# A change to a kernel

A Trainium2 kernel in raw Bass. Each change is traced through the code before it is run; then its result is given, and at the end why.

## The inputs

From the reference program:

~~~python
kernel_name = 'mk_xattn_seq_d2_seqx_r8_9a1179'
~~~

The reference program's inputs, by name, type and shape:

~~~text
x: float32 [4, 256, 256]
ctx_1024: float32 [4, 1601, 128]
mask_BxS2_bk0: bool [4, 1601]
L0_xattn_ln_q_g: float32 [256]
L0_xattn_ln_q_b: float32 [256]
L0_xattn_Wq: float32 [256, 1024]
L0_xattn_Wkv: float32 [128, 2048]
L0_xattn_Wo: float32 [1024, 256]
L0_xattn_attn_gate: float32 [1]
L0_xattn_ln_ff_g: float32 [256]
L0_xattn_ln_ff_b: float32 [256]
L0_xattn_W1: float32 [256, 1024]
L0_xattn_W2: float32 [1024, 256]
L0_xattn_ff_gate: float32 [1]
L1_xattn_W_mem: float32 [256, 128]
L1_xattn_W_gate: float32 [256, 512]
L1_xattn_b_gate: float32 [256]
L1_xattn_norm_w: float32 [256]
~~~

## The kernel

This version passes the check below. Parts that the changes do not touch are left out, as marked.

~~~python
import concourse.bass as bass
from concourse import mybir
from contextlib import ExitStack
F32 = mybir.dt.float32
F32R = mybir.dt.float32r
U8 = mybir.dt.uint8
ACT = mybir.ActivationFunctionType
ALU = mybir.AluOpType
AX = mybir.AxisListType
P = 128
BIG = 2.0 ** 100
RECIPROCAL_PARTS = 4
PAIRS = 8
KEY_GROUPS = 7
SCORE_STEPS = 8
AHEAD = {"S": PAIRS, "M": PAIRS, "N": PAIRS, "R": PAIRS, "K": PAIRS, "L": PAIRS, "U": PAIRS, "A": PAIRS, "D": PAIRS, "E": PAIRS,
         "F": PAIRS, "V": PAIRS // 2, "G": PAIRS // 2, "O": 1, "H": 1, "T": 1, "B": 1, "C": 1, "Y": 1, "P": 1, "X": 1, "Z": 1,
         "W": 1, "I": 1, "J": 1, "Q": PAIRS // 2}
FULL_EXTRAS = {2: "G.3 Q.3", 3: "T.1.0 T.1.1 T.1.2", 4: "T.1.3 T.1.4", 5: "W.1", 6: "G.4 Q.4", 7: "G.5 Q.5", 9: "O.0 H.0 G.6 Q.6"}
COLUMN_EXTRAS = {2: "B.1 J.1", 3: "X.1", 4: "Z.1 C.1 Y.1.0 Y.1.1 Y.1.2 Y.1.3", 5: "P.1.0 P.1.1 P.1.2 P.1.3", 7: "I.1.0 I.1.1"}
LAST_EXTRAS = {("A", 2): "s.0", ("A", 3): "s.1", ("A", 4): "s.2", ("A", 5): "n.0 n.1 n.2", ("F", 5): "z.0 z.1",
               ("R", 7): "w.0 h.0.0", ("S", 7, 6): "h.0.1 g.0.0 g.0.1", ("A", 7): "h.1.0",
               ("D", 7): "z.2 g.1.0 h.1.1 g.1.1"}
def items(words):
    return [(w[0],) + tuple(int(n) for n in w.split(".")[1:]) for w in words.split()]
def row_phase(j):
    out = [("M", j + 1, 0), ("S", j, 0), ("M", j + 1, 1)]
    for g in range(1, KEY_GROUPS):
        out += [("M", j + 1, g + 1), ("S", j, g)]
    return out
def full_phase(j):
    units = range(4) if j % 2 == 0 else range(4, KEY_GROUPS)
    n = j // 2 + 1
    out = [("N", j + 1)] + items(FULL_EXTRAS.get(j, ""))
    for c in range(4):
        out += [("K", j + 2, c), ("L", j + 2, c), ("E", j - 1, c)]
        if c < len(units):
            out.append(("V", n, units[c]))
    return out + [("F", j - 1), ("R", j + 1)]
def column_phase(j):
    return [("U", j)] + items(COLUMN_EXTRAS.get(j, "")) + [("A", j), ("D", j)]
def body_order():
    return [i for j in range(2, PAIRS + 2) for i in row_phase(j) + full_phase(j) + column_phase(j)]
def first_order(body):
    ahead = [i for i in body if i[1] >= AHEAD[i[0]]]
    early = items("""X.1 B.1 T.1.0 T.1.1 T.1.2 T.1.3 Z.1 T.1.4 W.1 J.1 C.1 Y.1.0 Y.1.1 P.1.0 Y.1.2 P.1.1 Y.1.3 P.1.2 P.1.3 G.4
                     K.8.0 K.8.1 Q.4 L.8.0 M.8.0 M.8.1 I.1.0 K.8.2 L.8.1 M.8.2 M.8.3 K.8.3 V.4.0 I.1.1 L.8.2 M.8.4 M.8.5 V.4.1
                     L.8.3 V.4.2 M.8.6 M.8.7 V.4.3 K.9.0 K.9.1 K.9.2 N.8 R.8 L.9.0 K.9.3 S.8.0 L.9.1 L.9.2 L.9.3""")
    behind_scores = items("V.4.4 V.4.5 V.4.6 G.5 Q.5")
    others = [i for i in ahead if i not in early + behind_scores]
    cut = others.index(("N", PAIRS + 1)) + 1
    return early + others[:cut] + behind_scores + others[cut:]
def cross_attention_kernel(nc, x, media, media_mask, ln_q_g, ln_q_b, Wq, Wkv, Wo, attn_gate,
                           ln_ff_g, ln_ff_b, W1, W2, ff_gate, W_mem, W_gate, b_gate, norm_w, out):
    BATCH, TOK, DIM = x.shape
    KEYS, MED = media.shape[1:]
    INNER = Wq.shape[1]
    FF = W1.shape[1]
    HD = 64
    QT = TOK // P
    DT = DIM // P
    FT = FF // P
    KT = -(-KEYS // P)
    TAIL = KEYS - (KT - 1) * P
    GROUPS = -(-KT // 2)
    KPAD = KEYS + KEYS % 2
    assert QT == 2 and DT == 2 and MED == P and TOK == 256 and KT % 2 == 1
    CHUNKS = [(0, 402), (402, 802), (802, 1202), (1202, KPAD)]
    NCH = len(CHUNKS)
    REAL_CHUNKS = [(c0, min(c1, KEYS)) for c0, c1 in CHUNKS]
    LN_EPS, RMS_EPS = 1e-5, 1e-6
    Q_SCALE = HD ** -0.5
    L1_SCALE = float(DIM) ** -0.5
    TURN = 3
    TUNITS = -(-KT // TURN)
    NEAR = 4 * HD
    assert (INNER // (2 * HD), GROUPS, NCH * QT, TUNITS) == (PAIRS, KEY_GROUPS, SCORE_STEPS, 5)
    ABANKS = 4
    BODY = body_order()
    FIRST = first_order(BODY)
    LAST = [k for i in BODY if i[1] < AHEAD[i[0]] for k in [i] + items(LAST_EXTRAS.get(i, ""))]
    assert sorted(FIRST) == sorted(i for i in BODY if i[1] >= AHEAD[i[0]])
    USES_BANK = "TWGKVRAOM"
    def side_banks():
        table, n = {}, 0
        for item in BODY:
            if item[0] == "M":
                n += n % 2
            if item[0] in USES_BANK:
                table[item] = n % ABANKS
                n += 2 if item[0] == "M" else 1
        return table
    BANK = side_banks()
    FIRST_BANKS = dict(zip(items("""T.1.0 T.1.1 T.1.2 T.1.3 T.1.4 W.1 G.4 K.8.0 K.8.1 K.8.2 K.8.3 V.4.0 V.4.1 V.4.2 V.4.3
                                    K.9.0 K.9.1 K.9.2 R.8 K.9.3 V.4.4 V.4.5 V.4.6 G.5"""),
                           (0, 1, 2, 3, 0, 1, 2, 3, 0, 1, 2, 3, 0, 1, 3, 0, 1, 2, 3, 0, 0, 2, 1, 3)))
    def bank_of(order, item):
        return FIRST_BANKS.get(item, BANK[item]) if order is FIRST else BANK[item]
    def banks_of(order, item):
        return [bank_of(order, item) + i for i in range(2 if item[0] == "M" else 1)]
    def back(item):
        return (item[0], item[1] - AHEAD[item[0]]) + item[2:]
    def in_score_sets(order, item):
        return order is FIRST and item[0] == "M" and item[1] == PAIRS
    def occupants(order, held):
        table, held = {}, dict(held)
        for item in order:
            if item[0] in USES_BANK and not in_score_sets(order, item):
                table[item] = [held[k] for k in banks_of(order, item) if k in held]
                for k in banks_of(order, item):
                    held[k] = item
        return table, held
    IN_FIRST, held = occupants(FIRST, {})
    held = {k: back(i) for k, i in held.items()}
    IN_BODY, held_after = occupants(BODY, held)
    assert held == {k: back(i) for k, i in held_after.items()}
    IN_LAST, _ = occupants(LAST, held)
    x_v = x.rearrange("b (t p) d -> b p t d", p=P)
    out_v = out.rearrange("b (t p) d -> b p t d", p=P)
    media_full = media[:, 0:(KT - 1) * P, :].rearrange("b (t p) e -> b p t e", p=P)
    media_tail = media[:, (KT - 1) * P:KEYS, :]
    LANES = 2
    assert BATCH % LANES == 0
    with ExitStack() as ctx:
        phase = ExitStack()
        def sb(name, shape, dt=F32):
            return ctx.enter_context(nc.sbuf_tensor(name, shape, dt))
        def ph(name, shape, dt=F32):
            return phase.enter_context(nc.sbuf_tensor(name, shape, dt))
        def sem(name):
            return ctx.enter_context(nc.semaphore(name))
# ... lines 132 to 143 left out
        wv_hi, wv_lo = ph("wv_hi", [P, INNER], F32R), ph("wv_lo", [P, INNER], F32R)
        mt_hi, mt_lo = ph("mt_hi", [MED, KPAD], F32R), ph("mt_lo", [MED, KPAD], F32R)
        mt = ph("mt", [MED, KEYS])
        wq = ph("wq", [P, DT, INNER])
        mask8 = ph("mask8", [P, BATCH, KEYS], U8)
# ... lines 149 to 163 left out
        acc = ph("acc", [P, 2, 2, TOK])
        mx = ph("mx", [P, QT, 2, NCH])
        m4 = ph("m4", [P, QT, 2])
        negl = ph("negl", [P, QT, 2, HD], F32R)
# ... lines 168 to 183 left out
        def lanes(name, shape, dt=F32):
            return [ph(f"{name}{lane}", shape, dt) for lane in range(LANES)]
# ... lines 186 to 205 left out
        psum = ctx.enter_context(nc.psum_tensor("psum", [P, 4096], F32))
# ... lines 207 to 210 left out
        lane_bank = [[lane_psum[lane][:, 512 * i:512 * (i + 1)] for i in range(4)] for lane in range(LANES)]
        assert BANK["A", 6] == 0 and BANK["A", 7] == BANK["R", 7] == 3 and BANK["O", 0] == 2
        turn_psum = [score_set[1][:, 0:512], score_set[1][:, 512:1024], aux[0], aux[1]]
        gate_psum, wctx_psum = score_set[0], aux[0]
# ... lines 215 to 218 left out
        PIECES = [(0, 1024), (1024, 1536), (1536, KEYS)]
        MEDIA_ORDER = [[(0, 0), (0, 1), (0, 2), (1, 0), (1, 1), (1, 2)], [(0, 0), (1, 0), (0, 1), (0, 2), (1, 1), (1, 2)]]
        PER = {"media_in": 32,
               "t_full": TUNITS, "w_full": 1, "g_full": PAIRS // 2, "k_full": NCH * PAIRS, "v_full": GROUPS * PAIRS // 2,
               "m_full": 2 * SCORE_STEPS * PAIRS, "r_full": PAIRS, "s_full": 2 * GROUPS * PAIRS, "ad_full": PAIRS,
               "o_full": 1,
               "k_hi": NCH * PAIRS, "v_in": GROUPS * PAIRS // 2, "q_hi": PAIRS // 2, "zt_in": 1, "nm_in": PAIRS,
               "p_ready": GROUPS * PAIRS, "od_in": PAIRS, "mt_hi": NCH, "part_in": TUNITS,
               "k_lo": NCH * PAIRS, "m_max": SCORE_STEPS * PAIRS, "m4_ready": PAIRS, "negl_ready": PAIRS,
               "q_lo": PAIRS // 2, "mt_in": TUNITS, "rec_ready": RECIPROCAL_PARTS * PAIRS, "ot_ready": PAIRS,
               "x1_ready": 1, "mt_mixed": NCH, "mt_lo": NCH, "inv_ready": 1, "qs_ready": 1, "var_ready": 1, "z_ready": 1,
               "maskrow_ready": 2, "attention_step": 6, "mask_summed": 1,
               "acc_done": (GROUPS - 2) * PAIRS, "acc_folded": PAIRS, "acc_ready": PAIRS, "rstd_ready": 1}
        NAMES = list(PER) + """norms_in norms_psum norms_ready weights_in consts identity kv_hi kv_split
            gates_ready gate_weights_in wg_psum wg_ready wctx_psum wctx_ready late_weights_in ff_var ff_rstd ff_z ff_turned ff_zt ff_hidden ff_gelu ff_out x2_ready x2t_psum x2t_ready gm_psum gm_hi_ready gm_lo_ready x0_in x_in mask0_in media0_in tail_step""".split()
        LANE_NAMES = """media_in media_t_psum media_hi media_lo pad_ready
            l1_scores l1_max l1_exp pt_psum pt_act pt_dve u_psum u_ready gx_psum gx_ready ctx_psum ctx_ready
            gate_ready fused_ready square_ready ssq_ready rms_ready out_ready out_stored""".split()
        S = {n: sem("s_" + n) for n in NAMES}
        S.update({(n, lane): sem(f"s_{n}_{lane}") for n in LANE_NAMES for lane in range(LANES)})
        S.update({(n, part): sem(f"s_{n}_{part}") for n in ("wk_in", "wv_in", "wq_in") for part in range(2)})
        TAIL_STEPS = 3 * LANES
        ROUNDS = BATCH // LANES
        def need(eng, name, it, per, k):
            if it * per + k > 0:
                eng.wait_ge(S[name], it * per + k)
        def upto(eng, name, b, k):
            if b * PER[name] + k > 0:
                eng.wait_ge(S[name], b * PER[name] + k)
        def emptied(eng, b, item):
            kind, n = item[0], item[1]
            if kind == "K":
                upto(eng, "k_lo", b, n * NCH + item[2] + 1)
            elif kind == "V":
                upto(eng, "v_in", b, n * GROUPS + item[2] + 1)
# ... lines 254 to 267 left out
        def split_mm(dst, parts):
            for n, (a, m) in enumerate(parts):
                mm = nc.tensor.matmul(dst, a, m, start=(n == 0), stop=(n == len(parts) - 1))
            return mm
        def hidden_psum(i, half):
            return first_hidden if (i, half) == (0, 0) else score_set[0] if half else score_set[1]
        def rows_of(t):
            return P if t < KT - 1 else TAIL
        def turned(u):
            return u * TURN * P, min((u + 1) * TURN * P, KEYS)
        block = ctx.enter_context(nc.Block())
        @block.sync
        def _(sp):
# ... lines 281 to 284 left out
            wq_v = Wq.rearrange("(t p) n -> p t n", p=P)
            for part, w in enumerate((slice(0, NEAR), slice(NEAR, INNER))):
                sp.dma_start(raw_kv[:, w], Wkv[:, w]).then_inc(S["wk_in", part], 16)
                sp.dma_start(wq[:, :, w], wq_v[:, :, w]).then_inc(S["wq_in", part], 16)
# ... lines 289 to 303 left out
            upto(sp, "g_full", BATCH - 1, PAIRS // 2)
            upto(sp, "k_full", BATCH - 1, PAIRS * NCH)
            upto(sp, "v_full", BATCH - 1, PAIRS // 2 * GROUPS)
            for dst, src in (
# ... lines 308 to 318 left out
            def store(it):
                for lane in range(LANES):
                    for t in range(QT):
                        need(sp, ("out_ready", lane), it, QT, t + 1)
                        sp.dma_start(out_v[it * LANES + lane, :, t, :], ress[lane][:, t, :])\
                            .then_inc(S["out_stored", lane], 16)
# ... lines 325 to 328 left out
                        .then_inc(S["media_in", lane], 16)
                    sp.dma_start(nats[lane][0:TAIL, KT - 1, :], media_tail[it * LANES + lane, :, :])\
                        .then_inc(S["media_in", lane], 16)
                if it:
                    store(it - 1)
            store(ROUNDS - 1)
            for lane in range(LANES):
                sp.wait_ge(S["out_stored", lane], 16 * QT * ROUNDS)
        @block.gpsimd
        def _(pool):
            nc.gpsimd.memset(ident[:, :], 0.0).then_inc(S["identity"], 1)
            pool.wait_ge(S["identity"], 1)
            nc.gpsimd.affine_select(out=ident[:, :], in_=ident[:, :], compare_op=ALU.not_equal, fill=1.0,
                                    base=0, pattern=[[-1, P]], channel_multiplier=1).then_inc(S["identity"], 1)
            nc.gpsimd.memset(mhalf[:, :, :], -0.5).then_inc(S["identity"], 1)
            pool.wait_ge(S["identity"], 3)
            def reciprocal_root(lane, done):
                nc.gpsimd.tensor_tensor(rstd[:, lane, :], var[:, lane, :], mhalf[:, 0, :], ALU.pow).then_inc(S[done], 1)
            def sums(b, next_batch):
                for j in range(PAIRS):
                    n0, a0 = j * GROUPS, j * (GROUPS - 2)
                    upto(pool, "p_ready", b, n0 + 2)
                    upto(pool, "ad_full", b, j)
                    nc.gpsimd.tensor_tensor(acc[:, :, :, :], ring[:, 0, :, :, :], ring[:, 1, :, :, :], ALU.add)\
                        .then_inc(S["acc_done"], 1)
                    for g in range(2, GROUPS - 1):
                        upto(pool, "p_ready", b, n0 + g + 1)
                        upto(pool, "acc_done", b, a0 + g - 1)
                        nc.gpsimd.tensor_tensor(acc[:, :, :, :], acc[:, :, :, :], ring[:, g, :, :, :], ALU.add)\
                            .then_inc(S["acc_done"], 1)
                    if next_batch and j == 3:
                        upto(pool, "var_ready", b, 2)
                        reciprocal_root(0, "rstd_ready")
                    if not next_batch and j == 4:
                        pool.wait_ge(S["ff_var"], BATCH - 1)
                        nc.gpsimd.tensor_tensor(rstd[:, 0:BATCH - 1, :], var[:, 0:BATCH - 1, :], mhalf[:, 0:BATCH - 1, :],
                                                ALU.pow).then_inc(S["ff_rstd"], 1)
            upto(pool, "var_ready", 0, 1)
            reciprocal_root(0, "rstd_ready")
            for n, w in enumerate((slice(0, NEAR), slice(NEAR, INNER))):
                if n:
                    pool.wait_ge(S["mt_lo"], NCH)
                for i, (name, lo, hi) in enumerate((("wk_in", wk_lo, wk_hi), ("wv_in", wv_lo, wv_hi))):
                    raw = raw_kv[:, i * INNER:(i + 1) * INNER]
                    pool.wait_ge(S[name, n], 16)
                    nc.gpsimd.tensor_copy(hi[:, w], raw[:, w]).then_inc(S["kv_hi"], 1)
                    pool.wait_ge(S["kv_hi"], 2 * n + i + 1)
                    nc.gpsimd.tensor_tensor(lo[:, w], raw[:, w], hi[:, w].bitcast(F32), ALU.subtract)\
                        .then_inc(S["kv_split"], 1)
            sums(0, True)
            for b in range(1, BATCH - 1):
                sums(b, True)
            sums(BATCH - 1, False)
            pool.wait_ge(S["ff_var"], BATCH)
            reciprocal_root(BATCH - 1, "ff_rstd")
            for it in range(ROUNDS):
                for lane in range(LANES):
                    need(pool, ("ssq_ready", lane), it, 1, 1)
                    reciprocal_root(lane, ("rms_ready", lane))
        @block.scalar
        def _(act):
            def turned_in(i):
                act.wait_ge(S["ff_turned"], i + 1)
                for t in range(DT):
                    last = nc.scalar.activation(zts[i][:, t, :], turn_psum[i][:, t * TOK:(t + 1) * TOK],
                                                ACT.Identity, scale=norms[:, 2, t:t + 1], bias=norms[:, 3, t:t + 1])
                last.then_inc(S["ff_zt"], 1)
            def gelu(i, half):
                act.wait_ge(S["ff_hidden"], 2 * i + half + 1)
                if half == 0 and i >= LANES:
                    act.wait_ge(S["ff_out"], i - LANES + 1)
                nc.scalar.activation(gts[i % LANES][:, 4 * half:4 * half + 4, :],
                                     hidden_psum(i, half).rearrange("p (c q) -> p c q", c=4), ACT.Gelu)\
                    .then_inc(S["ff_gelu"], 1)
            def x2_turned(i):
                act.wait_ge(S["x2t_psum"], i + 1)
                nc.scalar.copy(zts[i][:, :, :], x2t_bank[i].rearrange("p (t q) -> p t q", t=DT))\
                    .then_inc(S["x2t_ready"], 1)
            def memory_hi(i):
                act.wait_ge(S["gm_psum"], i + 1)
                nc.scalar.activation(gms_hi[i % LANES][:, :], gm_bank[i][:, 0:TOK], ACT.Copy, scale=L1_SCALE)\
                    .then_inc(S["gm_hi_ready"], 1)
            def tanh(it, lane):
                for t in range(QT):
                    need(act, ("ctx_ready", lane), it, QT, t + 1)
                    nc.scalar.activation(gate_s[lane][:, t, :], gate_s[lane][:, t, :],
                                         ACT.Tanh, scale=0.5).then_inc(S["gate_ready", lane], 1)
            def softmax(it, lane, t):
                need(act, ("l1_max", lane), it, QT, t + 1)
                nc.scalar.activation(p1s[lane][:, t, 0:KEYS], lane_psum[lane][:, 0:KEYS], ACT.Exp,
                                     bias=l1max[lane][:, t:t + 1],
                                     accum_out=l1den[lane][:, t:t + 1]).then_inc(S["l1_exp", lane], 1)
            def probabilities_in(it, lane):
                for u in range(0, GROUPS, 2):
                    need(act, ("pt_psum", lane), it, GROUPS, u + 1)
                    r = rows_of(2 * u)
                    w = 2 if 2 * u + 1 < KT else 1
                    nc.scalar.copy(pts[lane][0:r, 2 * u:2 * u + w, :],
                                   lane_bank[lane][u % 4][0:r, 0:w * TOK].rearrange("p (t q) -> p t q", t=w))\
                        .then_inc(S["pt_act", lane], 1)
            def u_in(it, lane):
                need(act, ("u_psum", lane), it, 1, 1)
                nc.scalar.copy(uts[lane][:, :], lane_bank[lane][3][:, 0:TOK]).then_inc(S["u_ready", lane], 1)
            def finish(it, lane):
                for t in range(QT):
                    need(act, ("fused_ready", lane), it, QT, t + 1)
                    nc.scalar.activation(squares[lane][:, t, :], fuseds[lane][:, t, :], ACT.Square,
                                         accum_out=l1sum[lane][:, t:t + 1]).then_inc(S["square_ready", lane], 1)
            def media_hi(it, lane, piece):
                c0, c1 = PIECES[piece]
                need(act, ("media_t_psum", lane), it, len(PIECES), piece + 1)
                nc.scalar.copy(mts_hi[lane][:, c0:c1], lane_psum[lane][:, c0:c1]).then_inc(S["media_hi", lane], 1)
            act.dma_start(xs[:, 0, :, :], x_v[0, :, :, :]).then_inc(S["x0_in"], 16)
            for i, row in enumerate((ln_q_g, ln_q_b, ln_ff_g, ln_ff_b)):
                act.dma_start(normrows[i * DT:(i + 1) * DT, :], row.rearrange("(t p) -> t p", p=P))\
                    .then_inc(S["norms_in"], 16)
            def attention(b, order):
                if order is FIRST:
                    act.wait_ge(S["norms_psum"], 1)
                    nc.scalar.copy(norms[:, :, :], score_set[0][:, 0:4 * DT].rearrange("p (a t) -> p a t", a=4))\
                        .then_inc(S["norms_ready"], 1)
                    act.wait_ge(S["norms_ready"], 1)
                for item in order:
# ... lines 452 to 454 left out
                    if kind == "B":
                        if order is FIRST:
                            act.wait_ge(S["mask0_in"], 16)
                        upto(act, "qs_ready", b, n)
                        nc.scalar.activation(unread[:, :], mask8[:, b + 1, :], ACT.Copy, accum_out=msum[:, 0:1])\
                            .then_inc(S["mask_summed"], 1)
                    elif kind == "P":
                        c0, c1 = REAL_CHUNKS[item[2]]
                        upto(act, "mt_mixed", b, NCH * n + item[2] + 1)
                        nc.scalar.copy(mt_hi[:, c0:c1], mt[:, c0:c1]).then_inc(S["mt_hi"], 1)
                    elif kind == "T":
                        c0, c1 = turned(item[2])
                        upto(act, "mt_in", b, n * TUNITS + item[2] + 1)
                        nc.scalar.activation(unread[:, c0:c1], mt[:, c0:c1], ACT.Copy,
                                             accum_out=part[:, item[2]:item[2] + 1]).then_inc(S["part_in"], 1)
                    elif kind == "I":
# ... lines 471 to 487 left out
                    elif kind == "K":
                        c0, c1 = CHUNKS[item[2]]
                        upto(act, "k_full", b, n * NCH + item[2] + 1)
                        nc.scalar.copy(k_hi[:, n % 2, c0:c1], bank[:, 0:c1 - c0]).then_inc(S["k_hi"], 1)
                    elif kind == "V":
# ... lines 493 to 506 left out
                    elif kind == "S":
                        g = item[2]
                        m = n * GROUPS + g
                        upto(act, "s_full", b, 2 * (m + 1))
                        if order is FIRST and item == ("S", PAIRS, 0):
                            act.wait_ge(S["kv_split"], 4)
                        if g < GROUPS - 1:
# ... lines 514 to 526 left out
                    elif kind == "g":
                        gelu(n, item[2])
            attention(-1, FIRST)
            act.wait_ge(S["weights_in"], 16 * 3)
            nc.scalar.activation(gates[:, :], gates[:, :], ACT.Tanh).then_inc(S["gates_ready"], 1)
# ... lines 532 to 568 left out
        def _(dve):
# ... lines 570 to 573 left out
            nc.vector.memset(negl[:, :, :, HD // 2:HD].bitcast(F32), 1.0 / 32)
            nc.vector.memset(mt_hi[:, KEYS:KPAD].bitcast(F32), 0.0)
            nc.vector.memset(mt_lo[:, KEYS:KPAD].bitcast(F32), 0.0).then_inc(S["consts"], 1)
            dve.wait_ge(S["identity"], 3)
            nc.vector.tensor_copy(identr[:, :], ident[:, :]).then_inc(S["consts"], 1)
            dve.wait_ge(S["x0_in"], 16)
            def tail_step(instruction):
                steps[1] += 1
                instruction.then_inc(S["tail_step"], 1)
                dve.wait_ge(S["tail_step"], steps[1])
            def statistics(i):
                for t in range(QT):
                    last = nc.vector.bn_stats(stat[:, i, t, :], xs[:, i, t, :])
                tail_step(last)
                nc.vector.memset(var[:, i, :], 0.0)
                for t in range(QT):
                    last = nc.vector.bn_aggr(mv[:, i, t, :], stat[:, i, t, :])
                tail_step(last)
                nc.vector.tensor_scalar(var[:, i, :], mv[:, i, :, 1], LN_EPS, None, ALU.add).then_inc(S["ff_var"], 1)
            def normalised(i):
                dve.wait_ge(S["ff_rstd"], 2 if i == BATCH - 1 else 1)
                for t in range(QT):
                    last = nc.vector.tensor_scalar(zs[i][:, t, :], xs[:, i, t, :], mv[:, i, t, 0:1],
                                                   rstd[:, i, t:t + 1], ALU.subtract, ALU.mult)
                last.then_inc(S["ff_z"], 1)
            def ff_sum(i):
                dve.wait_ge(S["ff_out"], i + 1)
                for t in range(QT):
                    last = nc.vector.scalar_tensor_tensor(xs[:, i, t, :], ff2_psum[i][:, t * DIM:(t + 1) * DIM],
                                                          gates[:, 1:2], xs[:, i, t, :], ALU.mult, ALU.add)
                last.then_inc(S["x2_ready"], 1)
            def memory_lo(i):
                dve.wait_ge(S["gm_hi_ready"], i + 1)
                nc.vector.scalar_tensor_tensor(gms_lo[i % LANES][:, :], gm_bank[i][:, 0:TOK], L1_SCALE,
                                               gms_hi[i % LANES][:, :].bitcast(F32), ALU.mult, ALU.subtract)\
                    .then_inc(S["gm_lo_ready"], 1)
            def media_lo(it, lane, piece):
                c0, c1 = PIECES[piece]
                need(dve, ("media_hi", lane), it, len(PIECES), piece + 1)
                nc.vector.tensor_tensor(mts_lo[lane][:, c0:c1], lane_psum[lane][:, c0:c1],
                                        mts_hi[lane][:, c0:c1].bitcast(F32), ALU.subtract)\
                    .then_inc(S["media_lo", lane], 1)
            def maximum(it, lane, t):
                for half, (c0, c1) in enumerate(((0, 1024), (1024, KEYS))):
                    need(dve, ("l1_scores", lane), it, 2 * QT, 2 * t + half + 1)
                    last = nc.vector.reduce_max(l1top[lane][:, half:half + 1], lane_psum[lane][:, c0:c1], axis=AX.X)
                tail_step(last)
                nc.vector.tensor_scalar(l1max[lane][:, t:t + 1], l1top[lane][:, 0:1], l1top[lane][:, 1:2], -1.0,
                                        ALU.max, ALU.mult).then_inc(S["l1_max", lane], 1)
            def probabilities_in(it, lane):
                for u in range(1, GROUPS, 2):
                    need(dve, ("pt_psum", lane), it, GROUPS, u + 1)
                    nc.vector.tensor_copy(pts[lane][:, 2 * u:2 * u + 2, :],
                                          lane_bank[lane][u % 4].rearrange("p (t q) -> p t q", t=2))\
                        .then_inc(S["pt_dve", lane], 1)
            def context(it, lane):
                need(dve, ("gx_ready", lane), it, 1, 1)
                for t in range(QT):
                    need(dve, ("ctx_psum", lane), it, QT, t + 1)
                    bank = lane_bank[lane][2 + t]
                    nc.vector.tensor_scalar(cxs[lane][:, t, :], bank[:, 0:DIM], l1rec[lane][:, t:t + 1], None, ALU.mult)
                    nc.vector.scalar_tensor_tensor(gate_s[lane][:, t, :], bank[:, DIM:2 * DIM], l1rec[lane][:, t:t + 1],
                                                   gxs[lane][:, t, :], ALU.mult, ALU.add)\
                        .then_inc(S["ctx_ready", lane], 1)
            def gate_of_tokens(it, lane):
                if it == 0 and lane == 0:
                    dve.wait_ge(S["gate_weights_in"], 16 * 3)
                need(dve, ("l1_exp", lane), it, QT, QT)
                tail_step(nc.vector.reciprocal(l1rec[lane][:, :], l1den[lane][:, :]))
                need(dve, ("gx_psum", lane), it, 1, 1)
                nc.vector.tensor_tensor(gxs[lane][:, :, :], lane_bank[lane][1].rearrange("p (t d) -> p t d", t=QT),
                                        bgate[:, :].unsqueeze(1).broadcast_to([P, QT, DIM]), ALU.add)\
                    .then_inc(S["gx_ready", lane], 1)
            def fuse(it, lane):
                for t in range(QT):
                    need(dve, ("gate_ready", lane), it, QT, t + 1)
                    tail_step(nc.vector.scalar_tensor_tensor(fuseds[lane][:, t, :], gate_s[lane][:, t, :], 1.0,
                                                             cxs[lane][:, t, :], ALU.add, ALU.mult))
                    nc.vector.scalar_tensor_tensor(fuseds[lane][:, t, :], fuseds[lane][:, t, :], 0.5,
                                                   xs[:, it * LANES + lane, t, :], ALU.mult, ALU.add)\
                        .then_inc(S["fused_ready", lane], 1)
            def mean_square(it, lane):
                need(dve, ("square_ready", lane), it, QT, QT)
                nc.vector.tensor_scalar(var[:, lane, :], l1sum[lane][:, :], 1.0 / DIM, RMS_EPS, ALU.mult, ALU.add)\
                    .then_inc(S["ssq_ready", lane], 1)
            def result(it, lane):
                need(dve, ("rms_ready", lane), it, 1, 1)
                need(dve, ("out_stored", lane), it, 16 * QT, 0)
                for t in range(QT):
                    nc.vector.scalar_tensor_tensor(ress[lane][:, t, :], fuseds[lane][:, t, :],
                                                   rstd[:, lane, t:t + 1], normw[:, :],
                                                   ALU.mult, ALU.mult).then_inc(S["out_ready", lane], 1)
            def attention(b, order):
                steps[0] = 0
                def step(instruction):
                    steps[0] += 1
                    instruction.then_inc(S["attention_step"], 1)
                    upto(dve, "attention_step", b, PER["attention_step"] + steps[0])
                for item in order:
# ... lines 673 to 685 left out
                    elif kind == "Z":
                        upto(dve, "rstd_ready", b, 2)
                        for t in range(QT):
                            last = nc.vector.tensor_scalar(z[:, t, :], xs[:, b + 1, t, :], mv[:, 0, t, 0:1],
                                                           rstd[:, 0, t:t + 1], ALU.subtract, ALU.mult)
                        last.then_inc(S["z_ready"], 1)
                    elif kind == "B":
                        upto(dve, "mask_summed", b, n + 1)
                        nc.vector.tensor_scalar(msum[:, 1:2], msum[:, 0:1], 0.5, None, ALU.is_le)
                        step(nc.vector.tensor_scalar(msum[:, 2:3], msum[:, 0:1], 1.0, None, ALU.max))
                        nc.vector.tensor_scalar(qs[:, :], msum[:, 1:2], -Q_SCALE, Q_SCALE, ALU.mult, ALU.add)\
                            .then_inc(S["qs_ready"], 1)
                        step(nc.vector.reciprocal(msum[:, 3:4], msum[:, 2:3]))
                    elif kind == "J":
                        nc.vector.tensor_scalar(inv8[:, :], mask8[:, b + 1, :], msum[:, 1:2], 0.5, ALU.max, ALU.is_lt)\
                            .then_inc(S["inv_ready"], 1)
                    elif kind == "T":
                        c0, c1 = turned(item[2])
                        upto(dve, "t_full", b, n * TUNITS + item[2] + 1)
                        nc.vector.scalar_tensor_tensor(mt[:, c0:c1], mask8[:, b + 1, c0:c1], msum[:, 1:2],
                                                       bank[:, 0:c1 - c0], ALU.max, ALU.mult).then_inc(S["mt_in"], 1)
                    elif kind == "C":
                        upto(dve, "part_in", b, (n + 1) * TUNITS)
                        step(nc.vector.reduce_sum(msum[:, 4:5], part[:, :], axis=AX.X))
                        upto(dve, "inv_ready", b, n + 1)
                        step(nc.vector.tensor_scalar(msum[:, 5:6], msum[:, 4:5], msum[:, 3:4], None, ALU.mult))
                    elif kind == "Y":
                        c0, c1 = REAL_CHUNKS[item[2]]
                        nc.vector.scalar_tensor_tensor(mt[:, c0:c1], inv8[:, c0:c1], msum[:, 5:6], mt[:, c0:c1],
                                                       ALU.mult, ALU.add).then_inc(S["mt_mixed"], 1)
                    elif kind == "P":
                        c0, c1 = REAL_CHUNKS[item[2]]
                        upto(dve, "mt_hi", b, NCH * n + item[2] + 1)
                        nc.vector.tensor_tensor(mt_lo[:, c0:c1], mt[:, c0:c1], mt_hi[:, c0:c1].bitcast(F32),
                                                ALU.subtract).then_inc(S["mt_lo"], 1)
                    elif kind == "Q":
                        upto(dve, "q_hi", b, n + 1)
                        bank = aux[bank_of(order, ("G", n))]
                        m = 2 * n % PAIRS
                        nc.vector.scalar_tensor_tensor(q_lo[:, m:m + 2, :], bank.rearrange("p (a q) -> p a q", a=2),
                                                       qs[:, 0:1], q_hi[:, m:m + 2, :].bitcast(F32),
                                                       ALU.mult, ALU.subtract).then_inc(S["q_lo"], 1)
                    elif kind == "L":
                        c0, c1 = CHUNKS[item[2]]
                        upto(dve, "k_hi", b, n * NCH + item[2] + 1)
                        nc.vector.tensor_tensor(k_lo[:, n % 2, c0:c1], aux[bank_of(order, ("K",) + item[1:])][:, 0:c1 - c0],
                                                k_hi[:, n % 2, c0:c1].bitcast(F32), ALU.subtract)\
                            .then_inc(S["k_lo"], 1)
                    elif kind == "M":
                        c, t = divmod(item[2], QT)
                        c0, c1 = CHUNKS[c]
                        upto(dve, "m_full", b, 2 * (n * SCORE_STEPS + item[2] + 1))
                        if in_score_sets(order, item):
                            pair = score_set[item[2] % 2].rearrange("p (h n) -> p h n", h=2)
                        else:
                            pair = aux_pair[BANK[item] // 2]
                        nc.vector.tensor_reduce(mx[:, t, :, c], pair[:, :, 0:min(c1, KEYS) - c0],
                                                axis=AX.X, op=ALU.max).then_inc(S["m_max"], 1)
                    elif kind == "N":
                        upto(dve, "m_max", b, (n + 1) * SCORE_STEPS)
                        nc.vector.tensor_reduce(m4[:, :, :], mx[:, :, :, :], axis=AX.X, op=ALU.max)\
                            .then_inc(S["m4_ready"], 1)
                        upto(dve, "m4_ready", b, n + 1)
                        if order is FIRST:
                            dve.wait_ge(S["consts"], 2)
                        nc.vector.tensor_scalar(negl[:, :, :, 0:HD // 2],
# ... lines 752 to 785 left out
                assert steps[0] in (0, PER["attention_step"]), steps[0]
            attention(-1, FIRST)
            dve.wait_ge(S["x_in"], 32 * (BATCH - 1))
            dve.wait_ge(S["gates_ready"], 1)
# ... lines 790 to 805 left out
            for it in range(ROUNDS):
                for lane, piece in MEDIA_ORDER[it]:
                    if it or (lane, piece) != (1, 2):
                        media_lo(it, lane, piece)
                    if it == 0 and (lane, piece) == (1, 0):
                        ff_sum(3)
                maximum(it, 0, 0)
# ... lines 813 to 838 left out
        def _(pe):
            mm = nc.tensor.matmul
            HEAD_ROWS = (slice(0, HD), slice(HD, P))
            pe.wait_ge(S["identity"], 3)
            def transpose_tokens(dst, src):
                for t in range(DT):
                    for q in range(QT):
                        last = nc.tensor.transpose(dst[:, t * TOK + q * P:t * TOK + (q + 1) * P],
                                                   src[:, q, t * P:(t + 1) * P], ident[:, :])
                return last
            def turn_z(i):
                pe.wait_ge(S["ff_z"], i + 1)
                if i < 2:
                    upto(pe, "p_ready", BATCH - 1, (PAIRS - 1) * GROUPS - 1)
                elif i == 2:
                    upto(pe, "od_in", BATCH - 1, PAIRS - 1)
                else:
                    pe.wait_ge(S["ff_gelu"], 1)
                transpose_tokens(turn_psum[i], zs[i]).then_inc(S["ff_turned"], 1)
            def turn_gate_weights():
                upto(pe, "p_ready", BATCH - 1, (PAIRS - 1) * GROUPS)
                pe.wait_ge(S["gate_weights_in"], 16 * 3)
                for f in range(2 * DT):
                    for t in range(DT):
                        last = nc.tensor.transpose(gate_psum[:, f * DIM + t * P:f * DIM + (t + 1) * P],
                                                   raw_wg[:, t, f * P:(f + 1) * P], ident[:, :])
                last.then_inc(S["wg_psum"], 1)
# ... lines 866 to 881 left out
            def ff_out(i):
                if i == 0:
                    pe.wait_ge(S["x1_ready"], BATCH)
                elif i >= 2:
                    pe.wait_ge(S["x2_ready"], i - 1)
                for t in range(QT):
                    for f in range(FT):
                        if t == 0 and f % 4 == 0:
                            pe.wait_ge(S["ff_gelu"], 2 * i + f // 4 + 1)
                        last = mm(ff2_psum[i][:, t * DIM:(t + 1) * DIM], gts[i % LANES][:, f, t * P:(t + 1) * P],
                                  w2[:, f, :], start=(f == 0), stop=(f == FT - 1))
                last.then_inc(S["ff_out"], 1)
            def turn_x2(i):
                pe.wait_ge(S["x2_ready"], i + 1)
                if i == 0:
                    pe.wait_ge(S["wctx_ready"], 1)
                elif i == 1:
                    pe.wait_ge(S["x2t_ready"], 1)
                transpose_tokens(x2t_bank[i], xs[:, i, :, :]).then_inc(S["x2t_psum"], 1)
            def turned_memory(i):
                pe.wait_ge(S["x2t_ready"], i + 1)
                if i == 0:
                    pe.wait_ge(S["ff_zt"], BATCH)
                elif i == 1:
                    pe.wait_ge(S["gm_lo_ready"], 1)
                for t in range(DT):
                    last = mm(gm_bank[i][:, 0:TOK], wm[:, t, :], zts[i][:, t, :], start=(t == 0), stop=(t == DT - 1))
                last.then_inc(S["gm_psum"], 1)
            def turn_media(it, lane, t0, t1):
                need(pe, ("media_in", lane), it, 32, 32)
                for t in range(t0, t1):
                    r = rows_of(t)
                    last = nc.tensor.transpose(lane_psum[lane][:, t * P:t * P + r], nats[lane][0:r, t, :],
                                               ident[0:r, 0:r])
                    if t in (7, 11, KT - 1):
                        last.then_inc(S["media_t_psum", lane], 1)
            def scores(it, lane, t):
# ... lines 919 to 924 left out
                hi, lo = mts_hi[lane], mts_lo[lane]
                for n, c0 in enumerate(range(0, KPAD, 512)):
                    c1 = min(c0 + 512, KPAD)
                    if t == 0 and n != 1:
                        need(pe, ("media_lo", lane), it, len(PIECES), max(n, 1))
                    last = split_mm(lane_psum[lane][:, c0:c1], [(gms_hi[lane][:, q], hi[:, c0:c1]),
# ... lines 931 to 934 left out
            def turn_probabilities(it, lane):
                need(pe, ("l1_exp", lane), it, QT, QT)
                for u in range(GROUPS):
                    if u >= 4:
                        w = u - 4
                        need(pe, *((("pt_dve", lane), it, GROUPS // 2) if w % 2 else
                                   (("pt_act", lane), it, GROUPS // 2 + 1)), w // 2 + 1)
                    for i, t in enumerate(range(2 * u, min(2 * u + 2, KT))):
                        r = rows_of(t)
                        for q in range(QT):
# ... lines 945 to 948 left out
            def weighted_media(it, lane):
                for t in range(KT):
                    r = rows_of(t)
                    last = mm(lane_bank[lane][3][:, 0:TOK], nats[lane][0:r, t, :], pts[lane][0:r, t, :],
                              start=(t == 0), stop=(t == KT - 1))
                last.then_inc(S["u_psum", lane], 1)
            def combine_weights():
                pe.wait_ge(S["wg_ready"], 1)
                pe.wait_ge(S["ff_zt"], 3)
                for t in range(DT):
                    nc.tensor.transpose(wctx_psum[:, t * P:(t + 1) * P], wm[:, t, :], ident[:, :])
                for t in range(DT):
                    last = mm(wctx_psum[:, DIM:2 * DIM], wm[:, t, :], wg[:, DT + t, :], start=(t == 0), stop=(t == DT - 1))
                last.then_inc(S["wctx_psum"], 1)
            def context(it, lane):
                need(pe, ("u_ready", lane), it, 1, 1)
                for q in range(QT):
                    mm(lane_bank[lane][2 + q], uts[lane][:, q * P:(q + 1) * P], wctx[:, :], start=True, stop=True)\
                        .then_inc(S["ctx_psum", lane], 1)
            def gate_of_tokens(it, lane):
                for q in range(QT):
                    for t in range(DT):
                        last = mm(lane_bank[lane][1][:, q * DIM:(q + 1) * DIM],
                                  zts[it * LANES + lane][:, t, q * P:(q + 1) * P], wg[:, t, :],
                                  start=(t == 0), stop=(t == DT - 1))
                last.then_inc(S["gx_psum", lane], 1)
            def attention(b, order):
                if order is FIRST:
                    pe.wait_ge(S["norms_in"], 16 * 4)
                    nc.tensor.transpose(score_set[0][:, 0:4 * DT], normrows[:, :], ident[0:4 * DT, 0:4 * DT])\
                        .then_inc(S["norms_psum"], 1)
                held = IN_FIRST if order is FIRST else IN_BODY if order is BODY else IN_LAST
                for item in order:
                    kind, n = item[0], item[1]
# ... lines 983 to 986 left out
                    if kind == "T":
                        if order is FIRST and item[2] == 0:
                            pe.wait_ge(S["media0_in"], 16)
                        elif item[2] == 2 * (order is FIRST):
                            upto(pe, "media_in", b, 32 * (n + 1))
                        for i, t in enumerate(range(TURN * item[2], min(TURN * (item[2] + 1), KT))):
                            r = rows_of(t)
                            last = nc.tensor.transpose(bank[:, i * P:i * P + r], nat0[0:r, t, :], ident[0:r, 0:r])
# ... lines 995 to 998 left out
                    elif kind == "G":
                        if order is FIRST and n < PAIRS // 2 + 2:
                            pe.wait_ge(S["wq_in", n - PAIRS // 2], 16)
                        upto(pe, "zt_in", b, n // (PAIRS // 2) + 1)
# ... lines 1003 to 1008 left out
                    elif kind == "K":
                        if order is FIRST and item == ("K", PAIRS, 0):
                            pe.wait_ge(S["consts"], 1)
                            pe.wait_ge(S["kv_split"], 1)
                        if order is FIRST and item == ("K", PAIRS + 2, 0):
                            pe.wait_ge(S["kv_split"], 4)
                        if n == PAIRS:
                            upto(pe, "mt_lo", b, NCH + item[2] + 1)
                        c0, c1 = CHUNKS[item[2]]
                        w = slice(n % PAIRS * P, (n % PAIRS + 1) * P)
                        split_mm(bank[:, 0:c1 - c0], [(wk_hi[:, w], mt_hi[:, c0:c1]), (wk_hi[:, w], mt_lo[:, c0:c1]),
                                                      (wk_lo[:, w], mt_hi[:, c0:c1])]).then_inc(S["k_full"], 1)
                    elif kind == "V":
                        u = item[2]
                        if n == PAIRS // 2:
                            upto(pe, "mt_lo", b, NCH + min(u + 1, NCH))
                            if order is FIRST:
                                pe.wait_ge(S["kv_split"], 2)
                        m = n % (PAIRS // 2)
                        w = slice(m * 256, (m + 1) * 256)
                        for i, t in enumerate(range(2 * u, min(2 * u + 2, KT))):
                            r = rows_of(t)
                            k = slice(t * P, t * P + r)
                            last = split_mm(bank[0:r, i * 256:(i + 1) * 256],
                                            [(mt_hi[:, k], wv_hi[:, w]), (mt_hi[:, k], wv_lo[:, w]),
                                             (mt_lo[:, k], wv_hi[:, w])])
                        last.then_inc(S["v_full"], 1)
# ... lines 1036 to 1174 left out
_INS = ['x', 'ctx_1024', 'mask_BxS2_bk0', 'L0_xattn_ln_q_g', 'L0_xattn_ln_q_b', 'L0_xattn_Wq', 'L0_xattn_Wkv',
        'L0_xattn_Wo', 'L0_xattn_attn_gate', 'L0_xattn_ln_ff_g', 'L0_xattn_ln_ff_b', 'L0_xattn_W1', 'L0_xattn_W2',
        'L0_xattn_ff_gate', 'L1_xattn_W_mem', 'L1_xattn_W_gate', 'L1_xattn_b_gate', 'L1_xattn_norm_w']
def kernel(**inputs):
# ... lines 1179 to 1184 left out
    for name in _INS:
        a = _np.ascontiguousarray(inputs[name])
        arrays[f"in_{name}_dram"] = a
        args.append(nc.dram_tensor(f"in_{name}_dram", a.shape, _mybir.dt.from_np(a.dtype), kind="ExternalInput").ap())
    shape = inputs['x'].shape
    args.append(nc.dram_tensor("out_0_dram", shape, _mybir.dt.float32, kind="ExternalOutput").ap())
# ... lines 1191 to 1194 left out
~~~

## The check

Each version is built for the chip and then run in the instruction-level simulator with its race detector on. The run must end, and the outputs must be finite and agree with the reference within bounds. A version can fail by a data race, a semaphore race, a deadlock, NaN or inf, wrong values, a read of memory that it has not written, or a refusal by the build. The simulator fills memory that was never written with NaN and refuses most reads of bytes that still belong to an earlier tile. The race detector takes semaphore waits and drains, with what follows from them, as order. Queue order serves between TensorE's matmuls and transposes, except in the row-tile case below; on another engine it does not order a compute instruction's write after an earlier compute instruction's read, whatever the distance. It also counts as data races, when nothing orders them, two engines on one PSUM bank and 32-partition quadrant, reads included; two matmuls from different row tiles of one tiling mode into one bank and quadrant; and two Pool instructions in which different Q7 cores both read or both write the same 16 partitions, the cores being counted from each operand's start partition. A wait on an engine's compute instruction covers its earlier compute instructions. Most reads of SBUF or PSUM bytes last written under another tensor's name are refused, padding included.

## Change 1, to the kernel above

~~~diff
--- before.py
+++ after.py
@@ -17,7 +17,7 @@
          "F": PAIRS, "V": PAIRS // 2, "G": PAIRS // 2, "O": 1, "H": 1, "T": 1, "B": 1, "C": 1, "Y": 1, "P": 1, "X": 1, "Z": 1,
          "W": 1, "I": 1, "J": 1, "Q": PAIRS // 2}
 FULL_EXTRAS = {2: "G.3 Q.3", 3: "T.1.0 T.1.1 T.1.2", 4: "T.1.3 T.1.4", 5: "W.1", 6: "G.4 Q.4", 7: "G.5 Q.5", 9: "O.0 H.0 G.6 Q.6"}
-COLUMN_EXTRAS = {2: "B.1 J.1", 3: "X.1", 4: "Z.1 C.1 Y.1.0 Y.1.1 Y.1.2 Y.1.3", 5: "P.1.0 P.1.1 P.1.2 P.1.3", 7: "I.1.0 I.1.1"}
+COLUMN_EXTRAS = {2: "B.1 X.1 J.1", 3: "Z.1", 4: "C.1 Y.1.0 Y.1.1 Y.1.2 Y.1.3", 5: "P.1.0 P.1.1 P.1.2 P.1.3", 7: "I.1.0 I.1.1"}
 LAST_EXTRAS = {("A", 2): "s.0", ("A", 3): "s.1", ("A", 4): "s.2", ("A", 5): "n.0 n.1 n.2", ("F", 5): "z.0 z.1",
                ("R", 7): "w.0 h.0.0", ("S", 7, 6): "h.0.1 g.0.0 g.0.1", ("A", 7): "h.1.0",
                ("D", 7): "z.2 g.1.0 h.1.1 g.1.1"}
@@ -86,6 +86,8 @@
         for item in BODY:
             if item[0] == "M":
                 n += n % 2
+            if item == ("G", PAIRS - 2):
+                n += 2
             if item[0] in USES_BANK:
                 table[item] = n % ABANKS
                 n += 2 if item[0] == "M" else 1
@@ -356,9 +358,14 @@
                         upto(pool, "acc_done", b, a0 + g - 1)
                         nc.gpsimd.tensor_tensor(acc[:, :, :, :], acc[:, :, :, :], ring[:, g, :, :, :], ALU.add)\
                             .then_inc(S["acc_done"], 1)
-                    if next_batch and j == 3:
+                    if next_batch and j == 2:
                         upto(pool, "var_ready", b, 2)
                         reciprocal_root(0, "rstd_ready")
+                    if next_batch and j == 5:
+                        for c, (c0, c1) in enumerate(REAL_CHUNKS):
+                            upto(pool, "mt_hi", b, NCH + c + 1)
+                            nc.gpsimd.tensor_tensor(mt_lo[:, c0:c1], mt[:, c0:c1], mt_hi[:, c0:c1].bitcast(F32),
+                                                    ALU.subtract).then_inc(S["mt_lo"], 1)
                     if not next_batch and j == 4:
                         pool.wait_ge(S["ff_var"], BATCH - 1)
                         nc.gpsimd.tensor_tensor(rstd[:, 0:BATCH - 1, :], var[:, 0:BATCH - 1, :], mhalf[:, 0:BATCH - 1, :],
@@ -713,7 +720,7 @@
                         c0, c1 = REAL_CHUNKS[item[2]]
                         nc.vector.scalar_tensor_tensor(mt[:, c0:c1], inv8[:, c0:c1], msum[:, 5:6], mt[:, c0:c1],
                                                        ALU.mult, ALU.add).then_inc(S["mt_mixed"], 1)
-                    elif kind == "P":
+                    elif kind == "P" and order is FIRST:
                         c0, c1 = REAL_CHUNKS[item[2]]
                         upto(dve, "mt_hi", b, NCH * n + item[2] + 1)
                         nc.vector.tensor_tensor(mt_lo[:, c0:c1], mt[:, c0:c1], mt_hi[:, c0:c1].bitcast(F32),
~~~

### Trace

1. The diff, hunk by hunk.
 - `COLUMN_EXTRAS`: X.1 moves from column phase 3 to 2 (between B.1 and J.1), and Z.1 from phase 4 to 3. C.1 and the Y items stay in 4, the P items in 5.
 - `side_banks`: `if item == ("G", PAIRS - 2): n += 2`, that is G.6. This shifts the side bank of G.6 and of every later user in BODY.
 - Pool `sums`: the rstd root moves from j == 3 to j == 2. At j == 5 four subtracts write `mt_lo` from `mt` and `mt_hi`, each incrementing `mt_lo`.
 - Vector "P": runs only for FIRST, so BODY no longer subtracts on Vector.

2. Bank counter. BODY runs j = 2..9. G.6 sits in FULL_EXTRAS[9], which reads "O.0 H.0 G.6 Q.6". ("O", 0) precedes G.6 there, so the assertion `BANK["O", 0] == 2` is untouched. A.6 and A.7 come in column phases 6 and 7, R.7 in full phase 6, all before phase 9, so `BANK["A", 6] == 0 and BANK["A", 7] == BANK["R", 7] == 3` also stays.

3. Users after G.6 in phase 9: K.11.c and V.5.units per c, then R.10, then A.9. Full phase 9 is odd, so units are 4, 5, 6 and V has n = 5. Counter before: row phase 8 or 9 begins with M, which evens n. Row phase 9 has M.10.0 to M.10.7, eight M's of 2, so n is even and 0 mod 2 after it.

4. Absolute check with O.0 = 2: after the last M, n mod 4 is 2 at O, because H is not in USES_BANK and N is not either. G.6 was at bank 3 and is now at 3 + 2 = 1 (mod 4). Then K.11.0, V.5.4, K.11.1, V.5.5, K.11.2, V.5.6, K.11.3, R.10, A.9. Old banks: K 0, V 1, K 2, V 3, K 0, V 1, K 2, R 3, A 0. New banks: G 1, K 2, V 3, K 0, V 1, K 2, V 3, K 0, R 1, A 2.

5. Does the wrap-around assertion `held == {k: back(i) for k, i in held_after.items()}` hold? `held` comes from FIRST using FIRST_BANKS for named items and BANK otherwise. Under `back`, the FIRST items behind the final occupants must match. Final BODY occupants, new: bank 0 K.11.3, bank 1 R.10, bank 2 A.9, bank 3 V.5.6. The old ones: bank 0 A.9, bank 1 V.5.6, bank 2 K.11.3, bank 3 R.10.
 - AHEAD for R is 8, so R.10 is not `ahead < 8`; all of these satisfy i[1] >= AHEAD: K.11, R.10, V.5. R.10 >= 8 yes, K.11 yes, A.9 yes, V.5 >= 4 yes.
 - All these items are in FIRST after `early` in BODY order, with BANK values. The `cut` inserts behind_scores after N.9.

6. Final occupants of FIRST: its tail is the BODY tail (phase 9 items from G.6 on all ahead), so every bank's last occupant is the same as BODY's if the phase 9 items after G.6 cover all four banks. K.11.3, R.10, A.9, V.5.6 cover 0, 1, 2, 3. None of these appears in FIRST_BANKS, so `held` is those four items and both sides agree. The assertion holds. O.0 has AHEAD 1, so it is not in FIRST; that does not alter the tail. G.6 is not in FIRST_BANKS.

7. Other bank assumptions. `aux_pair[BANK[item] // 2]` for M needs an even bank. The next pass starts again at BODY's first item with table values fixed, so M banks are unchanged. Does any item between FIRST's early part and phase 9 rely on fixed pairs? The occupants tables are recomputed, and the PE waits on `held[item]` through `emptied`. Part of `emptied` is left out (K and V printed). "Q" reads `aux[bank_of(order, ("G", n))]`, which follows the table, and so does L. Does LAST stay consistent? LAST keeps items below AHEAD, and `IN_LAST` is computed from `held`. Whether a tail step such as w.0 or h.0.0 in LAST uses a hard-coded bank cannot be seen fully; O.0 stays 2, and G.6 with the items after it are not in LAST (G AHEAD 4), so LAST's own banks are unchanged. What does change for LAST is which body items hold the banks on entry; `occupants(LAST, held)` covers the first use of each bank.

8. M as first occupant in a pass: row phase 2 starts with M.3.0, n = 0, banks 0 and 1. Occupants on entry are K.11.3 back to K.3.3 and R.10 to R.2. Emptying K waits on `k_lo` up to `n * NCH + 4` of pair 3, L.3.3, which is issued in full phase 9 of the previous pass as L.11.3. M.3.1 takes banks 2, 3: A.1 and V.1.6. Question: can this wait deadlock, for example A.1 emptied by something issued later? A.9 is followed by D.9 in the column phase, and the old layout already made M.3.0 wait on A.1 (bank 0), while the new one delays that to M.3.1. R.2 moves earlier, from M.3.1 to M.3.0; R.10 is issued before A.9, so its emptying is not later than what A.9 needed. No cycle follows from these.

9. Within phase 9, R.10 (bank 1) must wait for V.5.5's occupant. V.5.5 held bank 1, two uses back apart from K.11.2 and others. V.5.5 is emptied by `v_in`. A.9 takes bank 2 after K.11.2. K.11.0 takes bank 2 after O.0 there: PE waits for O.0 to be emptied. Who empties O.0, and is that consumer ahead of what K.11.0 needs? O's H step or a Vector x1 addition follows (`ot_ready`, `x1_ready`); formerly K.11.1 waited on O.0 at bank 2, after K.11.0 and V.5.4. The consumer, H.0 presumably, is listed immediately after O.0, before L.11.0 in both Vector and Scalar order. It depends on O only as far as printed, so no cycle with K.11.0 appears. G.6 in bank 1 waits on the last M.10.x that held banks 0, 1: M.10.7 is at 0, 1 (O at 2). G.6 previously took bank 3, held by M.10.6. M.10.7's `m_max` comes from Vector in row phase 9, before O's consumer; closed.

10. X and Z move. X is the statistics item, left out on Vector, counted by `var_ready` (the Pool waits for 2 at b = 0: FIRST gives one, BODY one). X uses xs of batch b + 1 and writes mv[:, 0], var[:, 0]. Z reads mv after `rstd_ready`. X.1 moves earlier; the previous reader of mv[:, 0] and rstd is Z of the prior order, earlier on Vector. The write of var by X.1 against the earlier Pool root read is ordered through Z's `rstd_ready` wait.
 Step counts: `attention_step` is 6 with B 2, C 2 and hence X 2. B precedes X, and X precedes C in both orders, and `steps[0]` counts in sequence, so values stay 1..6.
 Within B, the last step waits, so msum is ready for J after X.

11. Z.1 writes z in phase 3; the previous reader of z is W's transpose, for G. W.1 from the prior pass was in phase 5, and its `zt_in` was awaited for later G. Z.1 in the printed code has no wait of its own for W. W of the previous pass is followed by G.4 on PE, whose Q.4 waits `q_hi` on Vector, so Vector has seen PE past W. This holds for FIRST also, where W.1 precedes G.4 and Q.4.
 Does xs for b + 1 exist? Vector waits for x_in between FIRST and the BODY passes; moving X one phase earlier in the same queue does not remove that wait.

12. Does the Pool root at j == 2 deadlock? It waits for X.1 in Vector column phase 2, b-relative `var_ready` 2. Vector must reach column 2 without sums from j >= 3. The Pool's sums at j = 2 need p_ready of pair 2, issued in row phase 2 before column 2. Column 2 has U.2 and later A.2 and D.2; X.1 precedes A.2 and D.2. If U.2 awaits acc of pair 2, the sums for j = 2 are already issued before the root. Z.1 in column 3 awaits the root, which needs nothing from column 3. If the fold for pair 3 precedes Z, it needs sums j = 3, after the root, fine.

13. Pool subtract at j == 5 waits `mt_hi` NCH + 4 from Scalar P.1.3, in column phase 5. Scalar P waits `mt_mixed` from Y in column 4, fine. Scalar column 5 comes after S.5 of row phase 5, and Pool's sums for j = 5 need p_ready of pair 5, all Scalar-issued earlier. Could Vector's U.5 block on Pool's later work? Sums for j = 5 come first. Next pair's sums for j = 6 come after the subtracts; column phase 6 uses them later, and P items end in column 5. PE's K.8.c in full phase 6 waits `mt_lo` NCH + c + 1; Pool supplies it without needing PE beyond S.5. No cycle appears.

14. Ordering of `mt_lo` writes against its readers. In the previous pass the readers are PE's K up to K.7 of this b and V up to n = 3. Within BODY for batch b, which matmuls still read the old `mt_hi`/`mt_lo`? K.7.c is in full phase 5, as K.(j+2). V: n = j//2 + 1, phase 5 gives V.3.4 to V.3.6, and phase 6 gives V.4, the new. So last readers are K.7.3 and V.3.6 in full phase 5. Vector P was ordered by L.7.3 waiting `k_hi` and by `mt_hi` from Scalar, which drained K.7.3 and V.3.6. Scalar P waits only `mt_mixed`, but Scalar's queue holds K.7.3 (waited `k_full`) before it, and V.3.6 issued before F.4, R.6; the Scalar "V" item lines are left out. Scalar's P already overwrites `mt_hi`, which the same matmuls read, so Scalar's earlier waits must cover the readers. V.3.4, V.3.5, V.3.6 pair with c = 0, 1, 2, and K.7.3 is the last PE item among them; PE order with `k_full` for K.7.3 covers all earlier matmuls. Pool waits on Scalar's `mt_hi` increment, issued after Scalar had that wait, so the order is transitive.

15. Pool reads of `mt` against the next write of `mt`. The next T.1 writer on Vector is in phase 3 of batch b + 1, after Vector's waits on Pool's `acc_done` of later pairs, if those lie on Vector (`acc_folded` suggests so; lines left out). Pool's sums 6 and 7 follow and Vector's fold waits for them, covering the subtracts. Reads of `mt_hi` by Pool against Scalar's next P write: Scalar's P waits `mt_mixed`, incremented by Vector after that fold. Pool's `mt_lo` readers on PE wait `mt_lo`.
 Does Pool read `mt` after Y wrote it? Its `mt_hi` wait follows Scalar, which waited on Vector's `mt_mixed`; closed.

16. The `mt_lo` counter. FIRST: Vector increments 4 times, after `mt_hi` 1..4. BODY b = 0: Pool increments to 8. Two engines increment the semaphore, so a wait for 4 or less must not be met by Pool. Pool starts its fifth after waiting `mt_lo >= NCH` in its weight split, so Vector's four are complete. Then only Pool increments. `upto` for b: b*PER + NCH + c + 1 is 4b + 5 + c, matching Vector's former values; `mt_hi` at b, 4b + 4 + c + 1, matches Scalar's P.

17. Who else relied on Vector's wait for `mt_hi` in P? Vector's next write to `mt` in T must follow Scalar's reads of `mt`, and the Pool chain covers it because Pool waited on `mt_hi`. inv8 is Vector-only in print. `msum` is overwritten by Vector B next pass. PE LAST uses no P: P.1 has AHEAD 1, so it is excluded; Pool `next_batch` False likewise, giving matching counts for b = 0..BATCH-2.

18. Operands: Pool `tensor_tensor` with SBUF f32 inputs and F32R output is the form already used for wk_lo. KPAD column memset is untouched by `REAL_CHUNKS`. The first-quadrant starts match; no PSUM operand is involved. Each core handles its own 16 partitions, so core overlap is absent.

19. The order J after X: J reads mask8 and msum[:, 1:2], written before B's steps. inv8's prior reader in print, Y, is on Vector before B's steps, whose waits cover it; C awaits `inv_ready`. Closed.

20. Weighing: the riskiest new access is Pool writing `mt_lo` and reading `mt`, closed by `upto(pool, "mt_hi", b, NCH + c + 1)` with Scalar's K.7.3 wait before it, and on the far side by Vector's presumed waits on later sums. The bank shift is self-consistent through the tables. The remaining doubt is in left-out lines: the fold wait and the emptying of O.0 and R. The forecast is a pass.

Verdict before the run: it passes the check (chance of passing: 77 in 100).

### Result

The version passed the check. It also gave the right result on a Trainium2 chip.

## Why change 1 passed

A near version deadlocked:

~~~text
DeadlockException: Deadlock detected!
simulate(): machine quiescent with 34 timeline(s) still parked — deadlock:
  core 0 I-238: parked on SemWait { wait: SyncWait { sync_type: semaphore, id: 118, ant_name: Some("s_mt_hi"), wait_mode: sem_ge_imm, wait_value: Some(9), wait_reg: None }, receive_overhead_ns: 35 }
  core 0 I-2491: parked on SemWait { wait: SyncWait { sync_type: semaphore, id: 111, ant_name: Some("s_k_hi"), wait_mode: sem_ge_imm, wait_value: Some(33), wait_reg: None }, receive_overhead_ns: 7 }
[cut]
~~~

From that version to this one:

~~~diff
--- before.py
+++ after.py
@@ -364,5 +364,5 @@
                     if next_batch and j == 5:
                         for c, (c0, c1) in enumerate(REAL_CHUNKS):
-                            upto(pool, "mt_hi", b, 2 * NCH + c + 1)
+                            upto(pool, "mt_hi", b, NCH + c + 1)
                             nc.gpsimd.tensor_tensor(mt_lo[:, c0:c1], mt[:, c0:c1], mt_hi[:, c0:c1].bitcast(F32),
                                                     ALU.subtract).then_inc(S["mt_lo"], 1)
~~~

The easiest place to break is the moved `mt_lo` subtraction: Pool must start on new `mt_hi` halves, and PE cannot compute K.8 until Pool has finished. `PER` gives `mt_hi` NCH = 4 increments a batch. FIRST brings it to 4, and Scalar's P.1.0 to P.1.3 in the b = 0 pass bring it to 8. `upto(pool, "mt_hi", b, NCH + c + 1)` therefore waits for 5, 6, 7, 8. Each wait is met in that pass, and each orders Pool after the `mt_hi` copy that it reads.

The near version wrote `2 * NCH + c + 1`, so its first wait was 9, the value in I-238's message. The ninth increment comes from the next pass's P.1.0. That lies beyond K.8, where PE needs `upto(pe, "mt_lo", b, NCH + item[2] + 1)`, that is 5, which only the parked Pool can supply. Without K.8.0, Scalar cannot raise `s_k_hi` to 33. I-2491, waiting for 33 = 8 * 4 + 1, is likely Vector's L.8.0.

The deciding rule comes from the code's counts: a wait must name a value whose increments do not depend on what the waiter issues only after that wait. The write after old reads rests on Scalar's copy of K.7.3, which waits `k_full` before P on its queue. PE completes matmuls in order, as the Trainium skill's TensorE page says, so K.7.3 covers V.3.6.

The trace in hindsight. The forecast was right. A false claim: step 13 says that Pool supplies `mt_lo` without needing PE beyond S.5. Pool waits for Scalar's P.1 copies, and Scalar reaches them only after its K.7.3 copy, which waits for PE's K.7.3 in full phase 5, after S.5, as step 14 itself says. No cycle follows, because K.7.3 still precedes K.8. Step 10's "B precedes X" holds for the old and new BODY but not for FIRST, where `early` begins "X.1 B.1"; `steps[0]` counts in either order. Steps 13, 14 and 16 decided it: Pool's waits are 5 to 8 at b = 0, met by Scalar before K.8, with the last old readers K.7.3 and V.3.6 already finished. Step 16 also separates the two writers of `mt_lo` through `pool.wait_ge(S["mt_lo"], NCH)`. Steps 4 to 6 recount correctly: the final banks 0 to 3 hold K.11.3, R.10, A.9, V.5.6.

Steps 9, 10, 11, 12 and 15 rested partly on left-out lines: the emptying of O.0, X's two steps, W's read of `z`, U's waits and the fold's wait on Pool. The pass in the simulator shows no race or deadlock there, and the chip run gave the right result; neither shows which unseen line does the ordering.

To carry over. When a producer's work moves to another engine inside a batch loop, compute its wait value for the first batch and check that the increments reaching it come before the work that the moved result unblocks; then check the old readers of the overwritten buffer.
